# A change to a kernel

A Trainium2 kernel in raw Bass. Each change is traced through the code before it is run; then its result is given, and at the end why.

## The inputs

From the reference program:

~~~python
kernel_name = 'mk_seq_preln_d1_jaxref_r8_a8cc95'
~~~

The reference program's inputs, by name, type and shape:

~~~text
L0_attn_x: float32 [1, 2048, 256]
L0_attn_w_qkv: float32 [384, 256]
L0_attn_w_proj: float32 [256, 256]
L0_attn_q_gain: float32 [16]
L0_ffn_w_router: float32 [256, 8]
L0_ffn_w1: float32 [8, 256, 176]
L0_ffn_w2: float32 [8, 176, 256]
L0_ffn_w3: float32 [8, 256, 176]
L0_ffn_ws1: float32 [256, 352]
L0_ffn_ws2: float32 [352, 256]
L0_ffn_ws3: float32 [256, 352]
~~~

## The kernel

This version passes the check below. Parts that the changes do not touch are left out, as marked.

~~~python
from contextlib import ExitStack
import numpy as np
import concourse.bass as bass
from concourse import mybir
ALU = mybir.AluOpType
ACT = mybir.ActivationFunctionType
AX = mybir.AxisListType.X
F32 = mybir.dt.float32
F32R = mybir.dt.float32r
BF16 = mybir.dt.bfloat16
I32 = mybir.dt.int32
P = 128
T = 2048
D = 256
KD = D // P
NT = T // P
CH = 512
TPC = CH // P
NC = T // CH
NH, NKV, HD = 16, 4, 16
HPG = NH // NKV
QKV = (NH + 2 * NKV) * HD
HS = HPG + 1
QPROD = (0, 0, 0, 1, 1, 2)
KPROD = (0, 1, 2, 0, 1, 0)
KW = len(QPROD) * HD + 2
VW = 32
GROUP = 128
E, F, FS = 8, 176, 352
FI = P // E
ME = F // FI
M_TILES = ME + -(-FS // P)
FALL = E * F + FS
RMS_EPS = 1.1920929e-07
LN_EPS = 1e-05
SCALE = HD ** -0.5
NPB = 4
NSB = 3
LAG = 2
UNITS = [(j, kt) for j in range(NC) for kt in range(TPC * (j + 1))]
NU = len(UNITS)
LAST_OF = [max(u for u, (c, _) in enumerate(UNITS) if c == j) for j in range(NC)]
RPC = 3
ROUNDS = RPC * NC
PIECES = [("up", 0, k, part) for k in range(KD) for part in range(3)]
PIECES += [("down", m0, m1) for m0, m1 in ((0, 4), (4, 8), (8, ME), (ME, M_TILES))]
PIECES += [("up", 1, k, part) for k in range(KD) for part in range(3)]
PIECE_COLS = 4 * D
NEXT_ROUNDS = {26 + r: [("round", 1, r)] for r in range(ROUNDS - 2)}
NEXT_ROUNDS[NU - 1] = [("round", 1, r) for r in (ROUNDS - 2, ROUNDS - 1)]
FIRST_GROUP = {
    1: [("round", 0, r) for r in range(RPC, 2 * RPC)], 4: [("out", 0, 0)],
    8: [("round", 0, 6), ("round", 0, 7)], 9: [("round", 0, 8)], 12: [("out", 0, 1)],
    15: [("round", 0, 9)], 16: [("round", 0, 10)], 17: [("round", 0, 11)], 24: [("out", 0, 2)],
    **{30 + r: [("round", 1, r)] for r in range(ROUNDS - 3)},
    NU - 1: [("round", 1, r) for r in range(ROUNDS - 3, ROUNDS)],
}
MID_GROUP = {1: [("out", 1, 3)], 4: [("out", 0, 0)], 12: [("out", 0, 1)], 24: [("out", 0, 2)], **NEXT_ROUNDS}
LAST_GROUP = {
    1: [("out", 1, 3)], 4: [("out", 0, 0)], 2: [("weights",)], 12: [("out", 0, 1)],
    16: [("step", 0)], 18: [("step", 1)], 20: [("step", 2)], 21: [("step", 3)], 24: [("out", 0, 2)],
    28: [("step", 4)], 30: [("step", 5)], 32: [("step", 6)], 34: [("step", 7)], 36: [("step", 8)],
    NU - 1: [("out", 0, 3)],
}
STEPS = 9
STEP_AT = {1: 0, 3: 1, 4: 2, 5: 3, 8: 4, 10: 5, 11: 6, 13: 7, 14: 8}
def uses(schedule):
    return sum(len(v) for v in schedule.values())
X_FIRST = RPC
X_MID = X_FIRST + uses(FIRST_GROUP)
X_LAST = X_MID + (NKV - 2) * uses(MID_GROUP)
X_FFN = X_LAST + uses(LAST_GROUP)
def tile_rows(m):
    return P if m < M_TILES - 1 else FALL - (M_TILES - 1) * P
def first_col(u):
    j, kt = UNITS[u]
    return max(0, kt - TPC * j) * P
def on_diagonal(u):
    j, kt = UNITS[u]
    return kt >= TPC * j
def build(nc, x, w_qkv, w_proj, q_gain, w_router, w1, w2, w3, ws1, ws2, ws3, rope_cos, rope_sin, out):
    x_t = x.rearrange("a (t p) d -> (a p) t d", p=P)
    out_t = out.rearrange("a (t p) d -> (a p) t d", p=P)
    with ExitStack() as ctx:
        def sb(name, shape, dt, where=ctx):
            return where.enter_context(nc.sbuf_tensor(name, shape, dt))
        def sem(name):
            return ctx.enter_context(nc.semaphore(name))
# ... lines 89 to 108 left out
        o_sb = sb("o_sb", [P, CH], F32)
        rec = sb("rec", [P, TPC, HPG], F32)
        attn = ExitStack()
        qT = sb("qT", [KW, 2, HPG, T], BF16, attn)
        kT = sb("kT", [KW, 2, T], BF16, attn)
        prob = sb("prob", [P, NPB, HPG, CH], F32, attn)
        attn.close()
        ffn = ExitStack()
# ... lines 117 to 130 left out
        ffn.close()
        sb("hold_attention", [P, (2 * HPG * T + 2 * T) // 2 + NPB * HPG * CH], F32)
        prep = ExitStack()
        qkv = sb("qkv", [P, NT, QKV], F32, prep)
# ... lines 135 to 138 left out
        part1 = sb("part1", [P, NT, HS, HD], BF16, prep)
        part2 = sb("part2", [P, NT, HS, HD], BF16, prep)
        x_sb = sb("x_sb", [P, NT, D], F32, prep)
        xT_hi = sb("xT_hi", [P, 2, KD, CH], F32R, prep)
        xT_lo = sb("xT_lo", [P, 2, KD, CH], F32R, prep)
        tern = sb("tern", [P, 2, 3, D], BF16, prep)
        wload = sb("wload", [P, 2, 3, D], F32, prep)
        wb_proj = sb("wb_proj", [P, 2 * D], BF16, prep)
        prep.close()
        w1_hi = sb("w1_hi", [P, KD, FALL], F32R)
        w1_lo = sb("w1_lo", [P, KD, FALL], F32R)
        w3_hi = sb("w3_hi", [P, KD, FALL], F32R)
        w3_lo = sb("w3_lo", [P, KD, FALL], F32R)
        w2_hi = sb("w2_hi", [P, M_TILES, D], F32R)
        w2_lo = sb("w2_lo", [P, M_TILES, D], F32R)
        stage = sb("stage", [P, 2, PIECE_COLS], F32)
        xc_hi = sb("xc_hi", [P, KD, CH], F32R)
        xc_lo = sb("xc_lo", [P, KD, CH], F32R)
        sc = sb("sc", [P, 6, TPC, E], F32)
        comb_b = sb("comb_b", [P, CH], F32)
        ps = ctx.enter_context(nc.psum_tensor("ps", [P, 8, CH], F32))
        O_BANK, X_BANK = 6, 7
        xb = ps[:, X_BANK, :].bitcast(BF16)
        ld_w = [sem("ld_w_qkv"), sem("ld_w_proj")]
        ld_x = [sem(f"ld_x{c}") for c in range(NC)]
        ld_small = sem("ld_small")
        ld_stage = [sem("ld_stage0"), sem("ld_stage1")]
        ld_res = sem("ld_res")
        st_out = sem("st_out")
        consts = sem("consts")
        pool_passed = sem("pool_passed")
        dve_passed = sem("dve_passed")
        vseq = sem("vseq")
        wb_ready = sem("wb_ready")
        sign_ready = sem("sign_ready")
        tern_ready = sem("tern_ready")
        ternT = sem("ternT")
        wT_ready = sem("wT_ready")
        aff_ready = sem("aff_ready")
        xn_ready = sem("xn_ready")
        xT_psum = sem("xT_psum")
        xT_hi_ready = sem("xT_hi_ready")
        xT_lo_ready = sem("xT_lo_ready")
        qkv_psum = sem("qkv_psum")
        qkv_ready = sem("qkv_ready")
        stack_ready = sem("stack_ready")
        x_full = sem("x_full")
        x_free = sem("x_free")
        v_ready = sem("v_ready")
        s_ready = sem("s_ready")
        exp_done = sem("exp_done")
        mask_done = sem("mask_done")
        pv_done = sem("pv_done")
        o_copied = sem("o_copied")
        piece_done = sem("piece_done")
        ys_ready = sem("ys_ready")
        yT_hi_ready = sem("yT_hi_ready")
        x2_ready = sem("x2_ready")
        xc_hi_ready = sem("xc_hi_ready")
        logit_ready = sem("logit_ready")
        score_ready = sem("score_ready")
        comb_ready = sem("comb_ready")
        in_hi_ready = sem("in_hi_ready")
        in_lo_ready = sem("in_lo_ready")
        h1_ready = sem("h1_ready")
        h3_ready = sem("h3_ready")
        silc_ready = sem("silc_ready")
        sil_ready = sem("sil_ready")
        hid_ready = sem("hid_ready")
        hid_hi_ready = sem("hid_hi_ready")
# ... lines 209 to 211 left out
        def filled(j, m):
            return M_TILES * j + m + 3
        def reusable(j, m):
            return M_TILES * j + m + 1
        def step_use(j, n):
            if isinstance(j, int) and j == 0:
                return X_LAST + [v for u in sorted(LAST_GROUP) for v in LAST_GROUP[u]].index(("step", n)) + 1
            return X_FFN + STEPS * (j - 1) + n + 1
        def line(ap):
            return ap.rearrange("p t h d -> p (t h d)")
        def weight_parts(n, size):
            wb = (line(part1[:]), wb_proj[:])[n]
            mag = (line(wk_a[:]), wload[:, 0, :, :].rearrange("p r d -> p (r d)"))[n]
            sign = wload[:, n, :, :].rearrange("p r d -> p (r d)")
            return wb[:, 0:size], mag[:, 0:size], sign[:, 0:size]
        block = ctx.enter_context(nc.Block())
        @block.sync
        def _(sp):
            sp.sem_inc(st_out, 16)
            sp.dma_start(x_sb[:, 0:TPC, :], x_t[:, 0:TPC, :]).then_inc(ld_x[0], 16)
            sp.dma_start(wload[:, 0, :, :], w_qkv.rearrange("(r p) d -> p r d", p=P)).then_inc(ld_w[0], 16)
            for c in range(1, NC):
                sp.dma_start(x_sb[:, TPC * c:TPC * (c + 1), :], x_t[:, TPC * c:TPC * (c + 1), :]).then_inc(ld_x[c], 16)
            sp.dma_start(gain[:], q_gain.partition_broadcast(P)).then_inc(ld_small, 16)
            sp.dma_start(wr_f[:], w_router.rearrange("(k p) e -> p k e", p=P)).then_inc(ld_small, 16)
            sp.dma_start(cos_sb[:], rope_cos.rearrange("(t p) d -> p t d", p=P)).then_inc(ld_small, 16)
            sp.dma_start(sin_sb[:], rope_sin.rearrange("(t p) d -> p t d", p=P)).then_inc(ld_small, 16)
            sp.dma_start(wload[:, 1, 0:2, :], w_proj.rearrange("(r p) d -> p r d", p=P)).then_inc(ld_w[1], 16)
            sp.wait_ge(s_ready, 2 * NU * (NKV - 1))
            sp.dma_start(res[:], x_t[:, 0:TPC, :]).then_inc(ld_res, 16)
            sp.wait_ge(x_free, X_LAST)
            for n, piece in enumerate(PIECES):
                if n >= 2:
                    sp.wait_ge(piece_done, n - 1)
                buf, done = stage[:, n % 2, :], ld_stage[n % 2]
                if piece[0] == "up":
                    _, w, k, part = piece
                    rows = slice(k * P, (k + 1) * P)
                    if part < 2:
                        e0, e1 = part * E // 2, (part + 1) * E // 2
                        sp.dma_start(buf[:, 0:(e1 - e0) * F].rearrange("p (e f) -> p e f", f=F),
                                     (w1, w3)[w][e0:e1, rows, :].rearrange("e d f -> d e f")).then_inc(done, 16)
                    else:
                        sp.dma_start(buf[:, 0:FS], (ws1, ws3)[w][rows, :]).then_inc(done, 16)
                elif piece[2] <= ME:
                    _, m0, m1 = piece
                    for e in range(E):
                        sp.dma_start(
                            buf[FI * e:FI * (e + 1), 0:(m1 - m0) * D].rearrange("i (m d) -> i m d", d=D),
                            w2[e, m0 * FI:m1 * FI, :].rearrange("(m i) d -> i m d", i=FI)).then_inc(done, 16)
                else:
                    for m in range(ME, M_TILES):
                        r, o = tile_rows(m), (m - ME) * D
                        sp.dma_start(buf[0:r, o:o + D], ws2[(m - ME) * P:(m - ME) * P + r, :]).then_inc(done, 16)
            def store(j):
                sp.wait_ge(of_ready, j + 2)
                sp.dma_start(out_t[:, bass.ds(j * TPC, TPC), :], o_f[:]).then_inc(st_out, 16)
            with sp.Fori(0, NC - 1) as j:
                sp.wait_ge(x_free, step_use(j, 3))
                sp.dma_start(res[:], x_t[:, bass.ds((j + 1) * TPC, TPC), :]).then_inc(ld_res, 16)
                store(j)
            store(NC - 1)
            sp.wait_ge(st_out, 16 * (NC + 1))
        @block.gpsimd
        def _(pool):
            nc.gpsimd.memset(ident[:], 0.0).then_inc(consts, 1)
            nc.gpsimd.memset(ident_b[:], 0.0).then_inc(consts, 1)
            nc.gpsimd.memset(below[:], 1.0).then_inc(consts, 1)
            nc.gpsimd.memset(spread[:], 1.0).then_inc(consts, 1)
            nc.gpsimd.memset(v_sb[:], 0.0).then_inc(consts, 1)
            nc.gpsimd.memset(stack[:, :, HPG, KW - 2:KW], 1.0).then_inc(consts, 1)
            pool.wait_ge(consts, 6)
            nc.gpsimd.memset(v_sb[:, :, HD:HD + 1], 1.0).then_inc(consts, 1)
            for t in (ident, ident_b):
                nc.gpsimd.affine_select(out=t[:], in_=t[:], compare_op=ALU.not_equal, fill=1.0, base=0,
                                        pattern=[[-1, P]], channel_multiplier=1).then_inc(consts, 1)
            nc.gpsimd.affine_select(out=below[:], in_=below[:], compare_op=ALU.is_gt, fill=0.0, base=0,
                                    pattern=[[1, E], [-1, E]], channel_multiplier=0).then_inc(consts, 1)
            nc.gpsimd.affine_select(out=spread[:], in_=spread[:], compare_op=ALU.is_ge, fill=0.0, base=0,
                                    pattern=[[1, P]], channel_multiplier=-FI).then_inc(consts, 1)
            pool.wait_ge(consts, 11)
            nc.gpsimd.affine_select(out=spread[:], in_=spread[:], compare_op=ALU.is_ge, fill=0.0, base=FI - 1,
                                    pattern=[[-1, P]], channel_multiplier=FI).then_inc(consts, 1)
            pool.wait_ge(aff_ready, NC)
            for c in range(1, NC):
                for t in range(TPC * c, TPC * (c + 1)):
                    ins = nc.gpsimd.tensor_scalar(x_sb[:, t, :], x_sb[:, t, :], x_aff[:, 0, t:t + 1],
                                                  x_aff[:, 1, t:t + 1], ALU.mult, ALU.add)
                ins.then_inc(xn_ready, 1)
            with pool.Fori(0, NKV) as g:
                for u in range(NU):
                    if on_diagonal(u):
                        pool.wait_ge(exp_done, NSB + 2 * NU * g + 2 * (u + 1))
                        pool.sem_inc(pool_passed, 1)
                        c0 = first_col(u)
                        t = prob[:, u % NPB, :, c0:c0 + P]
                        nc.gpsimd.affine_select(out=t, in_=t, compare_op=ALU.is_ge, fill=0.0, base=0,
                                                pattern=[[0, HPG], [1, P]], channel_multiplier=-1
                                                ).then_inc(mask_done, 1)
            with pool.Fori(0, NC) as j:
                for m in range(ME):
                    pool.wait_ge(sil_ready, filled(j, m))
                    if m == 0:
                        pool.wait_ge(x_free, step_use(j, STEPS - 1))
                    pool.wait_ge(hid_ready, reusable(j, m))
                    nc.gpsimd.tensor_tensor(silc[:, m % 2, :], sil[:, m % 2, :], comb_b[:], ALU.mult
                                            ).then_inc(silc_ready, 1)
        @block.scalar
        def _(act):
            def normalise():
                act.wait_ge(aff_ready, 1)
                for t in range(TPC):
                    ins = nc.scalar.activation(x_sb[:, t, :], x_sb[:, t, :], ACT.Identity, bias=x_aff[:, 1, t:t + 1],
                                               scale=x_aff[:, 0, t:t + 1])
                ins.then_inc(xn_ready, 1)
            def high_part_x(c):
                act.wait_ge(xT_psum, c + 1)
                if c >= 2:
                    act.wait_ge(qkv_psum, TPC * (c - 1))
                nc.scalar.copy(xT_hi[:, c % 2], ps[:, 2 * (c % 2):2 * (c % 2) + 2, :]).then_inc(xT_hi_ready, 1)
            def take_qkv(c):
                for t in range(TPC * c, TPC * (c + 1)):
                    act.wait_ge(qkv_psum, t + 1)
                    nc.scalar.copy(qkv[:, t, :], ps[:, 4 + t % 3, 0:QKV]).then_inc(qkv_ready, 1)
            def magnitude_and_sign(n, size):
                wb, mag, sign = weight_parts(n, size)
                act.wait_ge(wb_ready, n + 1)
                nc.scalar.activation(mag, wb, ACT.Abs).then_inc(sign_ready, 1)
                nc.scalar.activation(sign, wb, ACT.Sign).then_inc(sign_ready, 1)
# ... lines 341 to 352 left out
            def exps(g, u):
                c0 = first_col(u)
                for hf in range(2):
                    n = 2 * u + hf
                    act.wait_ge(s_ready, 2 * NU * g + n + 1)
                    if hf == 0:
                        act.wait_ge(pv_done, NU * g + u + 1)
                    b = 2 * (n % NSB)
                    nc.scalar.activation(prob[:, u % NPB, 2 * hf:2 * hf + 2, c0:CH], ps[:, b:b + 2, c0:CH],
                                         ACT.Exp, scale=SCALE).then_inc(exp_done, 1)
            def high_part(n, j):
                act.wait_ge(x_full, step_use(j, n))
                if n < 2:
                    nc.scalar.copy(yT_hi[:, n % 2, :], ps[:, X_BANK, :]).then_inc(yT_hi_ready, 1)
                else:
                    if n == 4 and not (isinstance(j, int) and j == 0):
                        act.wait_ge(in_hi_ready, j)
                        act.wait_ge(in_lo_ready, j)
                    nc.scalar.copy(xc_hi[:, n % 2, :], ps[:, X_BANK, :]).then_inc(xc_hi_ready, 1)
            def step(n, j):
                if n in (0, 1, 4, 5):
                    high_part(n, j)
                if n == 6:
                    act.wait_ge(logit_ready, j + 1)
                    nc.scalar.activation(sc[:, 1], sc[:, 0], ACT.Exp, scale=-1.0).then_inc(score_ready, 1)
# ... lines 378 to 380 left out
            for u in range(NU):
                exps(NKV - 1, u)
                for kind, *args in LAST_GROUP.get(u - 2, ()):
                    if kind == "step":
                        step(args[0], 0)
            act.wait_ge(pv_done, NPB + NU * NKV)
            def hand_over(j):
                act.wait_ge(h3_ready, M_TILES * j + 1)
                act.wait_ge(xc_hi_ready, 2 * j + 2)
                nc.scalar.copy(xT2_hi[:], xc_hi[:].bitcast(F32)).then_inc(in_hi_ready, 1)
            def feed_forward(j, following):
                for m in range(M_TILES + 1):
                    if m < M_TILES:
                        r = tile_rows(m)
                        act.wait_ge(h1_ready, M_TILES * j + m + 1)
                        act.wait_ge(hid_ready, reusable(j, m))
                        nc.scalar.activation(sil[0:r, m % 2, :], ps[0:r, m % 2, :], ACT.Silu).then_inc(sil_ready, 1)
# ... lines 398 to 412 left out
        def _(dve):
            chain = {"n": 0, "base": 0}
            def link(ins):
                chain["n"] += 1
                ins.then_inc(vseq, 1)
                dve.wait_ge(vseq, chain["base"] + chain["n"])
            def looped(turn, per_turn):
                chain["before"] = chain["base"] + chain["n"]
                chain["base"], chain["n"] = chain["before"] + turn * per_turn, 0
            def loop_ends(turns, per_turn):
                assert chain["n"] == per_turn, (chain["n"], per_turn)
                chain["base"], chain["n"] = chain["before"] + turns * per_turn, 0
            V = nc.vector
            def rsqrt(n, src, mult, eps):
                a, i, y, t = (sm[:, q, 0:n] for q in (0, 1, 3, 2))
                link(V.tensor_scalar(a, src, mult, eps, ALU.mult, ALU.add))
                link(V.tensor_single_scalar(i.bitcast(I32), a.bitcast(I32), 1, ALU.logical_shift_right))
                link(V.tensor_scalar(y.bitcast(I32), i.bitcast(I32), -1.0, float(0x5f3759df), ALU.mult, ALU.add))
                for _ in range(3):
                    link(V.tensor_tensor(t, y, y, ALU.mult))
                    link(V.scalar_tensor_tensor(t, t, -0.5, a, ALU.mult, ALU.mult))
                    link(V.scalar_tensor_tensor(y, t, 1.5, y, ALU.add, ALU.mult))
                return y
            def round_weights(n, rows):
                dve.wait_ge(ld_w[n], 16)
                wb, _, _ = weight_parts(n, rows * D)
                V.tensor_copy(wb, wload[:, n, 0:rows, :].rearrange("p r d -> p (r d)")).then_inc(wb_ready, 1)
            def group_scales(n, rows):
                gr, size = rows * D // GROUP, rows * D
                _, mag, _ = weight_parts(n, size)
# ... lines 443 to 449 left out
                link(V.tensor_single_scalar(low, scale_b, 257.0 / 512.0, ALU.mult))
            def ternary(n, rows):
                gr, size = rows * D // GROUP, rows * D
                wb, mag, sign = weight_parts(n, size)
# ... lines 454 to 466 left out
                V.tensor_tensor(wt, wb, diff, ALU.add).then_inc(tern_ready, 1)
            def statistics_x(c0, c1):
                for c in range(c0, c1):
                    dve.wait_ge(ld_x[c], 16)
                    for t in range(TPC * c, TPC * (c + 1)):
                        ins = V.bn_stats(stats[:, t, :], x_sb[:, t, :])
                link(ins)
            def affine_x(c0, c1):
                t0, t1 = TPC * c0, TPC * c1
                for t in range(t0, t1):
                    ins = V.bn_aggr(mv[:, t, :], stats[:, t, :])
                link(ins)
                rs = rsqrt(t1 - t0, mv[:, t0:t1, 1], 1.0, LN_EPS)
                V.tensor_copy(x_aff[:, 0, t0:t1], rs)
                ins = V.scalar_tensor_tensor(x_aff[:, 1, t0:t1], mv[:, t0:t1, 0], -1.0, rs, ALU.mult, ALU.mult)
                ins.then_inc(aff_ready, c1 - c0)
            def low_part_x(c):
                dve.wait_ge(xT_hi_ready, c + 1)
                b = 2 * (c % 2)
                V.tensor_tensor(xT_lo[:, c % 2], ps[:, b:b + 2, :], xT_hi[:, c % 2].bitcast(F32), ALU.subtract
                                ).then_inc(xT_lo_ready, 1)
# ... lines 488 to 504 left out
            def norm_qk(g, t0, t1):
                nt = t1 - t0
                q = qkv[:, t0:t1, bass.ds(g * HPG * HD, HPG * HD)].rearrange("p t (h d) -> p t h d", d=HD)
                k = qkv[:, t0:t1, bass.ds(g * HD + NH * HD, HD)]
                a, b = wk_a[:, t0:t1], wk_b[:, t0:t1]
                V.tensor_tensor(a[:, :, 0:HPG, :], q, q, ALU.mult)
                link(V.tensor_tensor(a[:, :, HPG, :], k, k, ALU.mult))
                n = nt * HS
                link(V.tensor_reduce(sm[:, 4, 0:n], a.rearrange("p t h d -> p (t h) d"), AX, ALU.add))
                rs = rsqrt(n, sm[:, 4, 0:n], 1.0 / HD, RMS_EPS).rearrange("p (t h) -> p t h", h=HS)
                gq = gain[:, bass.ds(g * HPG, HPG)].unsqueeze(1).broadcast_to([P, nt, HPG])
                link(V.tensor_tensor(rs[:, :, 0:HPG], rs[:, :, 0:HPG], gq, ALU.mult))
                V.tensor_tensor(b[:, :, 0:HPG, :], q, rs[:, :, 0:HPG].unsqueeze(3).broadcast_to([P, nt, HPG, HD]),
                                ALU.mult)
                link(V.tensor_tensor(b[:, :, HPG, :], k, rs[:, :, HPG:HS].broadcast_to([P, nt, HD]), ALU.mult))
            def rotate(t0, t1):
                nt = t1 - t0
                a, b, c = wk_a[:, t0:t1], wk_b[:, t0:t1], wk_c[:, t0:t1]
                flat = lambda ap: ap.rearrange("p t h d -> p (t h d)")
                cos = cos_sb[:, t0:t1].unsqueeze(2).broadcast_to([P, nt, HS, HD])
                V.tensor_tensor(a, b, cos, ALU.mult)
                for to, frm in ((0, half), (half, 0)):
                    sin = sin_sb[:, t0:t1, to:to + half].unsqueeze(2).broadcast_to([P, nt, HS, half])
                    ins = V.tensor_tensor(c[:, :, :, to:to + half], b[:, :, :, frm:frm + half], sin, ALU.mult)
                link(ins)
                link(V.tensor_tensor(flat(b), flat(a), flat(c), ALU.add))
            def split(g, t0, t1):
                nt = t1 - t0
                a, b, c, p1, p2 = (z[:, t0:t1] for z in (wk_a, wk_b, wk_c, part1, part2))
                flat = lambda ap: ap.rearrange("p t h d -> p (t h d)")
                link(V.tensor_copy(flat(p1), flat(b)))
                link(V.tensor_tensor(flat(a), flat(b), flat(p1), ALU.subtract))
                link(V.tensor_copy(flat(p2), flat(a)))
                link(V.tensor_tensor(flat(c), flat(a), flat(p2), ALU.subtract))
                parts = (p1, p2, c)
                for n in range(len(QPROD)):
                    V.tensor_copy(stack[:, t0:t1, 0:HPG, n * HD:(n + 1) * HD], parts[QPROD[n]][:, :, 0:HPG, :])
                    V.tensor_copy(stack[:, t0:t1, HPG, n * HD:(n + 1) * HD], parts[KPROD[n]][:, :, HPG, :])
                for n in range(2):
                    s = shift_parts[:, n, bass.ds(g * HPG, HPG)].unsqueeze(1).broadcast_to([P, nt, HPG])
                    ins = V.tensor_copy(stack[:, t0:t1, 0:HPG, KW - 2 + n], s)
                ins.then_inc(stack_ready, 1)
            xuse = {"base": 0, "n": 0}
            def next_use():
                xuse["n"] += 1
                dve.wait_ge(x_full, xuse["base"] + xuse["n"])
            def take_rounds(par, r0, r1):
                for r in range(r0, r1):
                    next_use()
                    c, i = r // RPC, r % RPC
                    to = slice(c * CH, (c + 1) * CH)
                    if i < RPC - 1:
                        V.tensor_copy(qT[:, bass.ds(par, 1), 2 * i:2 * i + 2, to].rearrange("p a h c -> p (a h) c"),
                                      xb[0:KW, :].rearrange("p (h c) -> p h c", h=2)).then_inc(x_free, 1)
                    else:
                        V.tensor_copy(kT[:, bass.ds(par, 1), to].rearrange("p a c -> p (a c)"),
                                      xb[0:KW, 0:CH]).then_inc(x_free, 1)
            def values(g):
                dve.wait_ge(pv_done, NPB + NU * g)
                V.tensor_copy(v_sb[:, :, 0:HD], qkv[:, :, bass.ds(g * HD + (NH + NKV) * HD, HD)]
                              ).then_inc(v_ready, 1)
            def copy_output(g, j):
                dve.wait_ge(pv_done, NPB + NU * g + LAST_OF[j] + 1)
                V.tensor_copy(o_sb[:], ps[:, O_BANK, :]).then_inc(o_copied, 1)
            def take_output(g, j):
                next_use()
                o = ps[:, X_BANK, :].rearrange("p (t h d) -> p t h d", t=TPC, h=HPG)
                link(V.reciprocal(rec[:], o[:, :, :, HD]))
                for t in range(TPC):
                    ins = V.tensor_tensor(
                        y_sb[:, TPC * j + t, bass.ds(g * HPG * HD, HPG * HD)].rearrange("p (h d) -> p h d", d=HD),
                        o[:, t, :, 0:HD], rec[:, t, :].unsqueeze(2).broadcast_to([P, HPG, HD]), ALU.mult)
                ins.then_inc(x_free, 1)
            def output(g, j):
                copy_output(g, j)
                take_output(g, j)
# ... lines 581 to 591 left out
            for c in range(1, NC):
# ... lines 593 to 596 left out
                if c == 1:
                    norm_qk(0, 2 * TPC, NT)
                    output(0, 0)
                if c < NC - 1:
                    rotate(TPC * (c + 1), TPC * (c + 2))
                if c == 2:
                    output(0, 1)
            norm_qk(1, 0, NT)
            output(0, NC - 2)
            rotate(0, NT)
            split(1, 0, NT)
            take_rounds(1, 0, 4)
            group_scales(1, D // P)
            take_rounds(1, 4, 6)
            ternary(1, D // P)
            take_rounds(1, 6, ROUNDS - 3)
            copy_output(0, NC - 1)
            values(1)
            take_rounds(1, ROUNDS - 3, ROUNDS)
            assert xuse["n"] == X_MID, xuse
            PER_GROUP = 26
            with dve.Fori(1, NKV - 1) as g:
                looped(g - 1, PER_GROUP)
                xuse["base"], xuse["n"] = X_MID + (g - 1) * uses(MID_GROUP), 0
                take_output(g - 1, NC - 1)
                output(g, 0)
                norm_qk(g + 1, 0, NT)
                rotate(0, NT)
                output(g, 1)
                split(g + 1, 0, NT)
                output(g, 2)
                take_rounds((g + 1) % 2, 0, ROUNDS - 2)
                copy_output(g, NC - 1)
                values(g + 1)
                take_rounds((g + 1) % 2, ROUNDS - 2, ROUNDS)
                assert xuse["n"] == uses(MID_GROUP)
                loop_ends(NKV - 2, PER_GROUP)
            xuse["base"], xuse["n"] = X_LAST, 0
            def split_piece(n):
                loads = [1 if p[0] == "up" else E if p[2] <= ME else M_TILES - ME for p in PIECES]
                dve.wait_ge(ld_stage[n % 2], 16 * sum(loads[n % 2:n + 1:2]))
                buf = stage[:, n % 2, :]
                if PIECES[n][0] == "up":
                    _, w, k, part = PIECES[n]
                    hi, lo = ((w1_hi, w1_lo), (w3_hi, w3_lo))[w]
                    if part < 2:
                        he = E // 2
                        src = buf[:, 0:he * F].rearrange("p (e m i) -> p m e i", e=he, i=FI)
                        at = lambda z: z[:, k, 0:E * F].rearrange("p (m e i) -> p m e i", e=E, i=FI)[
                            :, :, part * he:(part + 1) * he]
                    else:
                        src = buf[:, 0:FS]
                        at = lambda z: z[:, k, E * F:FALL]
                    link(V.tensor_copy(at(hi), src))
                    ins = V.tensor_tensor(at(lo), src, at(hi).bitcast(F32), ALU.subtract)
                else:
                    _, m0, m1 = PIECES[n]
                    spans = [(P, m0, m1)] if m1 <= ME else [(P, m0, m1 - 1), (tile_rows(m1 - 1), m1 - 1, m1)]
                    for rows, a, b in spans:
                        src = buf[0:rows, (a - m0) * D:(b - m0) * D].rearrange("p (m d) -> p m d", d=D)
                        link(V.tensor_copy(w2_hi[0:rows, a:b, :], src))
                        ins = V.tensor_tensor(w2_lo[0:rows, a:b, :], src, w2_hi[0:rows, a:b, :].bitcast(F32),
                                              ALU.subtract)
                ins.then_inc(piece_done, 1)
            def rows_of(j):
                return y_sb[:, bass.ds(j * TPC, TPC), :]
            def statistics(rows):
                dve.sem_inc(dve_passed, 1)
                for t in range(TPC):
                    ins = V.bn_stats(stats[:, t, :], rows[:, t, :])
                link(ins)
                dve.sem_inc(dve_passed, 1)
                for t in range(TPC):
                    ins = V.bn_aggr(mv[:, t, :], stats[:, t, :])
                link(ins)
            def rms_y(j):
                for t in range(TPC):
                    ins = V.bn_stats(stats[:, t, :], rows_of(j)[:, t, :])
                link(ins)
                for t in range(TPC):
                    ins = V.bn_aggr(mv[:, t, :], stats[:, t, :])
                link(ins)
                ms = sm[:, 4, 0:TPC]
                link(V.tensor_tensor(ms, mv[:, 0:TPC, 0], mv[:, 0:TPC, 0], ALU.mult))
                link(V.tensor_tensor(ms, ms, mv[:, 0:TPC, 1], ALU.add))
                link(V.tensor_copy(y_scale[:, TPC * j:TPC * (j + 1)], rsqrt(TPC, ms, 1.0, RMS_EPS)))
            def scale_y(j):
                for t in range(TPC):
                    ins = V.tensor_tensor(ys[:, t, :], rows_of(j)[:, t, :],
                                          y_scale[:, bass.ds(j * TPC + t, 1)].broadcast_to([P, D]), ALU.mult)
                ins.then_inc(ys_ready, 1)
            def low_part(n, j):
                next_use()
                hi, lo, ready = (yT_hi, yT_lo, yT_hi_ready) if n < 2 else (xc_hi, xc_lo, xc_hi_ready)
                dve.wait_ge(ready, 2 * j + n % 2 + 1)
                V.tensor_tensor(lo[:, n % 2, :], ps[:, X_BANK, :], hi[:, n % 2, :].bitcast(F32), ALU.subtract
                                ).then_inc(x_free, 1)
            def add_residual(n, j):
                next_use()
                if n == 2:
                    dve.wait_ge(ld_res, 16 * j + 16)
                t0 = 2 * (n - 2)
                flat = lambda ap: ap.rearrange("p t d -> p (t d)")
                V.tensor_tensor(flat(rows_of(j)[:, t0:t0 + 2, :]), ps[:, X_BANK, :], flat(res[:, t0:t0 + 2, :]), ALU.add
                                ).then_inc(x_free, 1)
            def scale_x2(j):
                for t in range(TPC):
                    ins = V.tensor_scalar(ys[:, t, :], rows_of(j)[:, t, :], mv[:, t, 0:1], sm[:, 3, t:t + 1],
                                          ALU.subtract, ALU.mult)
                ins.then_inc(x2_ready, 1)
            def logits(j):
                next_use()
                lg = ps[:, X_BANK, 0:TPC * 2 * E].rearrange("p (t c e) -> p t e c", t=TPC, c=2)
                link(V.tensor_reduce(sc[:, 0], lg, AX, ALU.add))
                dve.sem_inc(x_free, 1)
                dve.sem_inc(logit_ready, 1)
            def combine(j):
                dve.wait_ge(score_ready, j + 1)
                s = sc[:, 2]
                link(V.tensor_single_scalar(s, sc[:, 1], 1.0, ALU.add))
                link(V.reciprocal(s, s))
                mine = s.unsqueeze(3).broadcast_to([P, TPC, E, E])
                other = s.unsqueeze(2).broadcast_to([P, TPC, E, E])
                V.tensor_tensor(cmp_[:, 0], other, mine, ALU.is_gt)
                link(V.tensor_tensor(cmp_[:, 1], other, mine, ALU.is_equal))
                link(V.tensor_tensor(cmp_[:, 1], cmp_[:, 1], below[:].unsqueeze(1).broadcast_to([P, TPC, E, E]),
                                     ALU.mult))
                link(V.tensor_tensor(cmp_[:, 0], cmp_[:, 0], cmp_[:, 1], ALU.add))
                link(V.tensor_reduce(sc[:, 3], cmp_[:, 0], AX, ALU.add))
                link(V.tensor_single_scalar(sc[:, 3], sc[:, 3], 1.5, ALU.is_lt))
                link(V.tensor_tensor(sc[:, 4], sc[:, 3], s, ALU.mult))
                link(V.tensor_reduce(sm[:, 4, 0:TPC], sc[:, 4], AX, ALU.add))
                link(V.reciprocal(sm[:, 4, 0:TPC], sm[:, 4, 0:TPC]))
                V.tensor_tensor(sc[:, 5], sc[:, 4], sm[:, 4, 0:TPC].unsqueeze(2).broadcast_to([P, TPC, E]),
                                ALU.mult).then_inc(comb_ready, 1)
            def take_combine(n, j):
                next_use()
                if n == 7:
                    V.tensor_copy(combT[:], ps[0:E, X_BANK, :]).then_inc(x_free, 1)
                else:
                    if not isinstance(j, int):
                        dve.wait_ge(silc_ready, ME * j)
                    V.tensor_copy(comb_b[:], ps[:, X_BANK, :]).then_inc(x_free, 1)
            def hand_over(j):
                dve.wait_ge(h3_ready, M_TILES * j + 1)
                V.tensor_copy(xT2_lo[:], xc_lo[:].bitcast(F32)).then_inc(in_lo_ready, 1)
            g = NKV - 1
            take_output(g - 1, NC - 1)
            next_use()
            V.tensor_copy(wpT[:].rearrange("p k c -> p (k c)"), xb[:, 0:KD * D]).then_inc(x_free, 1)
            output(g, 0)
            for n in range(5):
                split_piece(n)
            output(g, 1)
            rms_y(0)
            scale_y(0)
            low_part(0, 0)
            split_piece(5)
            split_piece(6)
            low_part(1, 0)
            split_piece(7)
            add_residual(2, 0)
            split_piece(8)
            add_residual(3, 0)
            split_piece(9)
            output(g, 2)
            dve.wait_ge(x_free, step_use(0, 3))
            statistics(rows_of(0))
            rsqrt(TPC, mv[:, 0:TPC, 1], 1.0, LN_EPS)
            scale_x2(0)
            rms_y(1)
            low_part(4, 0)
            split_piece(10)
            low_part(5, 0)
            split_piece(11)
            split_piece(12)
            logits(0)
            combine(0)
            take_combine(7, 0)
            split_piece(13)
            rms_y(2)
            take_combine(8, 0)
            split_piece(14)
            split_piece(15)
            output(g, 3)
            assert xuse["n"] == uses(LAST_GROUP)
            hand_over(0)
            dve.wait_ge(x_free, X_FFN)
            rms_y(3)
            def feed_forward(j, following):
                for m in range(M_TILES + 1):
                    if m < M_TILES:
                        r = tile_rows(m)
                        if m < ME:
                            dve.wait_ge(silc_ready, ME * j + m + 1)
                            a = silc[:, m % 2, :]
                        else:
                            dve.wait_ge(sil_ready, filled(j, m))
                            a = sil[0:r, m % 2, :]
                        dve.wait_ge(h3_ready, M_TILES * j + m + 2)
                        dve.wait_ge(hid_hi_ready, reusable(j, m))
                        dve.wait_ge(hid_lo_ready, reusable(j, m))
                        V.tensor_tensor(hid[0:r, m % 2, :], a, ps[0:r, 2 + m % 2, :], ALU.mult).then_inc(hid_ready, 1)
                    if m >= 1:
                        q = m - 1
                        r = tile_rows(q)
                        dve.wait_ge(hid_hi_ready, filled(j, q))
                        dve.wait_ge(down_done, reusable(j, q))
                        V.tensor_tensor(hid_lo[0:r, q % 2, :], hid[0:r, q % 2, :], hid_hi[0:r, q % 2, :].bitcast(F32),
                                        ALU.subtract).then_inc(hid_lo_ready, 1)
                    if not following:
                        continue
# ... lines 809 to 814 left out
                    elif m == 7:
                        rsqrt(TPC, mv[:, 0:TPC, 1], 1.0, LN_EPS)
                        scale_x2(i)
                    n = STEP_AT.get(m)
                    if n in (0, 1, 4, 5):
                        low_part(n, i)
                    elif n in (2, 3):
                        add_residual(n, i)
# ... lines 823 to 825 left out
                    elif n in (7, 8):
                        take_combine(n, i)
                if following:
                    hand_over(j + 1)
                dve.wait_ge(down_done, filled(j, M_TILES - 1))
                dve.wait_ge(st_out, 16 * j + 16)
                V.tensor_tensor(o_f[:].rearrange("p t d -> p (t d)"), ps[:, 4:6, :].rearrange("p b c -> p (b c)"),
                                rows_of(j).rearrange("p t d -> p (t d)"), ALU.add).then_inc(of_ready, 1)
            PER_CHUNK = 25
            with dve.Fori(0, NC - 1) as j:
                looped(j, PER_CHUNK)
                xuse["base"], xuse["n"] = X_FFN + STEPS * j, 0
# ... lines 838 to 841 left out
        def _(pe):
            M = nc.tensor.matmul
# ... lines 844 to 850 left out
            pe.wait_ge(consts, 12)
            def turn_ternary(n, rows):
                pe.wait_ge(tern_ready, n + 1)
                for k in range(KD):
                    for r in range(rows):
                        o = (k * rows + r) * P
                        ins = nc.tensor.transpose(xb[:, o:o + P], tern[:, n, r, k * P:(k + 1) * P], ident_b[:])
                return ins
# ... lines 859 to 893 left out
            def next_use():
                pe.wait_ge(x_free, xuse["base"] + xuse["n"])
                xuse["n"] += 1
            def turn_round(r, parts):
# ... lines 898 to 909 left out
            def scores(g, u, par):
                j, kt = UNITS[u]
                c0 = first_col(u)
                for hf in range(2):
                    n = 2 * u + hf
                    prev = n - NSB if n >= NSB else [q - 2 * NU for q in range(2 * NU) if q % NSB == n][-1]
                    pe.wait_ge(exp_done, NSB + 2 * NU * g + prev + 1)
                    for h in range(2 * hf, 2 * hf + 2):
                        ins = M(ps[:, 2 * (n % NSB) + h % 2, c0:CH],
# ... lines 919 to 923 left out
            def times_values(g, u):
# ... lines 925 to 930 left out
                if on_diagonal(u):
                    pe.wait_ge(mask_done, len(diagonal) * g + diagonal.index(u) + 1)
                else:
                    pe.wait_ge(exp_done, NSB + 2 * NU * g + 2 * (u + 1))
                for h in range(HPG):
                    ins = M(ps[VW * h:VW * (h + 1), O_BANK, c0:CH], v_sb[:, kt, :], prob[:, u % NPB, h, c0:CH],
# ... lines 937 to 939 left out
            def turn_output(g, j):
                pe.wait_ge(o_copied, NC * g + j + 2)
                next_use()
                for t in range(TPC):
                    ins = nc.tensor.transpose(ps[:, X_BANK, t * P:(t + 1) * P], o_sb[:, t * P:(t + 1) * P], ident[:])
                ins.then_inc(x_full, 1)
            def turn_half(src, k):
                for t in range(TPC):
                    ins = nc.tensor.transpose(ps[:, X_BANK, t * P:(t + 1) * P], src[:, t, k * P:(k + 1) * P], ident[:])
                ins.then_inc(x_full, 1)
# ... lines 950 to 1003 left out
            def attend(g, schedule, following, parts_next=None):
                for q in range(NU):
                    u = q + LAG
                    if u < NU:
                        if isinstance(g, int) and g == 0 and UNITS[u][1] == 0 and UNITS[u][0] > 0:
                            pe.wait_ge(x_free, xuse["base"] + xuse["n"])
                        scores(g, u, g % 2)
                    elif following:
                        if u == NU:
                            pe.wait_ge(x_free, xuse["base"] + xuse["n"])
                        scores(g + 1, u - NU, (g + 1) % 2)
                    times_values(g, q)
# ... lines 1016 to 1029 left out
            assert xuse["n"] == uses(LAST_GROUP)
            pe.wait_ge(piece_done, len(PIECES))
            def up(j, m):
                r = tile_rows(m)
                if m == 0:
                    pe.wait_ge(in_hi_ready, j + 1)
                    pe.wait_ge(in_lo_ready, j + 1)
                for hi, lo, bank, done in ((w1_hi, w1_lo, 0, h1_ready), (w3_hi, w3_lo, 2, h3_ready)):
                    pe.wait_ge(sil_ready if bank == 0 else hid_ready, reusable(j, m))
                    n = 0
                    for k in range(KD):
                        for w, a in ((hi, xT2_hi), (hi, xT2_lo), (lo, xT2_hi)):
                            ins = M(ps[0:r, bank + m % 2, :], w[:, k, m * P:m * P + r], a[:, k, :],
                                    start=(n == 0), stop=(n == 3 * KD - 1))
                            n += 1
                    ins.then_inc(done, 1)
            def down(j, m):
                r = tile_rows(m)
                if m == 0:
# ... lines 1049 to 1061 left out
            def feed_forward(j, following):
                for m in range(M_TILES + 2):
                    if m < M_TILES:
                        up(j, m)
                    if m >= 2:
                        down(j, m - 2)
                    if following and m in STEP_AT:
                        step(STEP_AT[m], j + 1)
# ... lines 1070 to 1073 left out
_INS = {
# ... lines 1075 to 1078 left out
FLOOR = 2.0 ** -27 * 1.34375
def rope_tables():
    inv = (np.float32(1.0) / np.float32(10000.0) ** (np.arange(0, HD, 2, dtype=np.float32) / np.float32(HD)))
    angle = np.outer(np.arange(T, dtype=np.float32), inv.astype(np.float32)).astype(np.float32)
    c, s = np.cos(angle).astype(np.float32), np.sin(angle).astype(np.float32)
    return np.concatenate([c, c], 1), np.concatenate([s, -s], 1)
def kernel(**inputs):
# ... lines 1086 to 1089 left out
    def give(name, a):
        a = np.ascontiguousarray(a)
        arrays[f"in_{name}"] = a
        args[name] = nc.dram_tensor(f"in_{name}", a.shape, mybir.dt.from_np(a.dtype), kind="ExternalInput").ap()
# ... lines 1094 to 1098 left out
    args["out"] = nc.dram_tensor("out", (1, T, D), F32, kind="ExternalOutput").ap()
# ... lines 1100 to 1103 left out
~~~

## The check

Each version is built for the chip and then run in the instruction-level simulator with its race detector on. The run must end, and the outputs must be finite and agree with the reference within bounds. A version can fail by a data race, a semaphore race, a deadlock, NaN or inf, wrong values, a read of memory that it has not written, or a refusal by the build. The simulator fills memory that was never written with NaN and refuses most reads of bytes that still belong to an earlier tile. The race detector takes semaphore waits and drains, with what follows from them, as order. Queue order serves between TensorE's matmuls and transposes, except in the row-tile case below; on another engine it does not order a compute instruction's write after an earlier compute instruction's read, whatever the distance. It also counts as data races, when nothing orders them, two engines on one PSUM bank and 32-partition quadrant, reads included; two matmuls from different row tiles of one tiling mode into one bank and quadrant; and two Pool instructions in which different Q7 cores both read or both write the same 16 partitions, the cores being counted from each operand's start partition. A wait on an engine's compute instruction covers its earlier compute instructions. Most reads of SBUF or PSUM bytes last written under another tensor's name are refused, padding included.

## Change 1, to the kernel above

~~~diff
--- before.py
+++ after.py
@@ -43,9 +43,10 @@
 RPC = 3
 ROUNDS = RPC * NC
 PIECES = [("up", 0, k, part) for k in range(KD) for part in range(3)]
-PIECES += [("down", m0, m1) for m0, m1 in ((0, 4), (4, 8), (8, ME), (ME, M_TILES))]
+PIECES += [("down", m0, m1) for m0, m1 in ((0, 3), (3, 6), (6, 9), (9, ME), (ME, M_TILES))]
 PIECES += [("up", 1, k, part) for k in range(KD) for part in range(3)]
-PIECE_COLS = 4 * D
+PIECE_COLS = 3 * D
+NST = 3
 NEXT_ROUNDS = {26 + r: [("round", 1, r)] for r in range(ROUNDS - 2)}
 NEXT_ROUNDS[NU - 1] = [("round", 1, r) for r in (ROUNDS - 2, ROUNDS - 1)]
 FIRST_GROUP = {
@@ -70,6 +71,7 @@
 X_MID = X_FIRST + uses(FIRST_GROUP)
 X_LAST = X_MID + (NKV - 2) * uses(MID_GROUP)
 X_FFN = X_LAST + uses(LAST_GROUP)
+LOW_PIECES = {3: range(0, 4), 11: range(4, 10), 23: range(10, len(PIECES))}
 def tile_rows(m):
     return P if m < M_TILES - 1 else FALL - (M_TILES - 1) * P
 def first_col(u):
@@ -151,7 +153,7 @@
         w3_lo = sb("w3_lo", [P, KD, FALL], F32R)
         w2_hi = sb("w2_hi", [P, M_TILES, D], F32R)
         w2_lo = sb("w2_lo", [P, M_TILES, D], F32R)
-        stage = sb("stage", [P, 2, PIECE_COLS], F32)
+        stage = sb("stage", [P, NST, PIECE_COLS], F32)
         xc_hi = sb("xc_hi", [P, KD, CH], F32R)
         xc_lo = sb("xc_lo", [P, KD, CH], F32R)
         sc = sb("sc", [P, 6, TPC, E], F32)
@@ -162,7 +164,7 @@
         ld_w = [sem("ld_w_qkv"), sem("ld_w_proj")]
         ld_x = [sem(f"ld_x{c}") for c in range(NC)]
         ld_small = sem("ld_small")
-        ld_stage = [sem("ld_stage0"), sem("ld_stage1")]
+        ld_stage = [sem(f"ld_stage{i}") for i in range(NST)]
         ld_res = sem("ld_res")
         st_out = sem("st_out")
         consts = sem("consts")
@@ -190,6 +192,7 @@
         mask_done = sem("mask_done")
         pv_done = sem("pv_done")
         o_copied = sem("o_copied")
+        piece_hi = sem("piece_hi")
         piece_done = sem("piece_done")
         ys_ready = sem("ys_ready")
         yT_hi_ready = sem("yT_hi_ready")
@@ -224,6 +227,21 @@
             mag = (line(wk_a[:]), wload[:, 0, :, :].rearrange("p r d -> p (r d)"))[n]
             sign = wload[:, n, :, :].rearrange("p r d -> p (r d)")
             return wb[:, 0:size], mag[:, 0:size], sign[:, 0:size]
+        def piece_parts(n):
+            buf = stage[:, n % NST, :]
+            if PIECES[n][0] == "up":
+                _, w, k, part = PIECES[n]
+                hi, lo = ((w1_hi, w1_lo), (w3_hi, w3_lo))[w]
+                if part == 2:
+                    return [(buf[:, 0:FS], hi[:, k, E * F:FALL], lo[:, k, E * F:FALL])]
+                he = E // 2
+                at = lambda z: z[:, k, 0:E * F].rearrange("p (m e i) -> p m e i", e=E, i=FI)[
+                    :, :, part * he:(part + 1) * he]
+                return [(buf[:, 0:he * F].rearrange("p (e m i) -> p m e i", e=he, i=FI), at(hi), at(lo))]
+            _, m0, m1 = PIECES[n]
+            spans = [(P, m0, m1)] if m1 <= ME else [(P, m0, m1 - 1), (tile_rows(m1 - 1), m1 - 1, m1)]
+            return [(buf[0:rows, (a - m0) * D:(b - m0) * D].rearrange("p (m d) -> p m d", d=D),
+                     w2_hi[0:rows, a:b, :], w2_lo[0:rows, a:b, :]) for rows, a, b in spans]
         block = ctx.enter_context(nc.Block())
         @block.sync
         def _(sp):
@@ -241,9 +259,9 @@
             sp.dma_start(res[:], x_t[:, 0:TPC, :]).then_inc(ld_res, 16)
             sp.wait_ge(x_free, X_LAST)
             for n, piece in enumerate(PIECES):
-                if n >= 2:
-                    sp.wait_ge(piece_done, n - 1)
-                buf, done = stage[:, n % 2, :], ld_stage[n % 2]
+                if n >= NST:
+                    sp.wait_ge(piece_done, n - NST + 1)
+                buf, done = stage[:, n % NST, :], ld_stage[n % NST]
                 if piece[0] == "up":
                     _, w, k, part = piece
                     rows = slice(k * P, (k + 1) * P)
@@ -298,16 +316,27 @@
                     ins = nc.gpsimd.tensor_scalar(x_sb[:, t, :], x_sb[:, t, :], x_aff[:, 0, t:t + 1],
                                                   x_aff[:, 1, t:t + 1], ALU.mult, ALU.add)
                 ins.then_inc(xn_ready, 1)
-            with pool.Fori(0, NKV) as g:
+            def mask(g, u):
+                pool.wait_ge(exp_done, NSB + 2 * NU * g + 2 * (u + 1))
+                pool.sem_inc(pool_passed, 1)
+                c0 = first_col(u)
+                t = prob[:, u % NPB, :, c0:c0 + P]
+                nc.gpsimd.affine_select(out=t, in_=t, compare_op=ALU.is_ge, fill=0.0, base=0,
+                                        pattern=[[0, HPG], [1, P]], channel_multiplier=-1).then_inc(mask_done, 1)
+            def low_piece(n):
+                pool.wait_ge(piece_hi, n + 1)
+                for src, hi, lo in piece_parts(n):
+                    ins = nc.gpsimd.tensor_tensor(lo, src, hi.bitcast(F32), ALU.subtract)
+                ins.then_inc(piece_done, 1)
+            with pool.Fori(0, NKV - 1) as g:
                 for u in range(NU):
                     if on_diagonal(u):
-                        pool.wait_ge(exp_done, NSB + 2 * NU * g + 2 * (u + 1))
-                        pool.sem_inc(pool_passed, 1)
-                        c0 = first_col(u)
-                        t = prob[:, u % NPB, :, c0:c0 + P]
-                        nc.gpsimd.affine_select(out=t, in_=t, compare_op=ALU.is_ge, fill=0.0, base=0,
-                                                pattern=[[0, HPG], [1, P]], channel_multiplier=-1
-                                                ).then_inc(mask_done, 1)
+                        mask(g, u)
+            for u in range(NU):
+                if on_diagonal(u):
+                    mask(NKV - 1, u)
+                for n in LOW_PIECES.get(u, ()):
+                    low_piece(n)
             with pool.Fori(0, NC) as j:
                 for m in range(ME):
                     pool.wait_ge(sil_ready, filled(j, m))
@@ -621,8 +650,8 @@
                 take_output(g - 1, NC - 1)
                 output(g, 0)
                 norm_qk(g + 1, 0, NT)
+                output(g, 1)
                 rotate(0, NT)
-                output(g, 1)
                 split(g + 1, 0, NT)
                 output(g, 2)
                 take_rounds((g + 1) % 2, 0, ROUNDS - 2)
@@ -632,32 +661,12 @@
                 assert xuse["n"] == uses(MID_GROUP)
                 loop_ends(NKV - 2, PER_GROUP)
             xuse["base"], xuse["n"] = X_LAST, 0
-            def split_piece(n):
+            def high_piece(n):
                 loads = [1 if p[0] == "up" else E if p[2] <= ME else M_TILES - ME for p in PIECES]
-                dve.wait_ge(ld_stage[n % 2], 16 * sum(loads[n % 2:n + 1:2]))
-                buf = stage[:, n % 2, :]
-                if PIECES[n][0] == "up":
-                    _, w, k, part = PIECES[n]
-                    hi, lo = ((w1_hi, w1_lo), (w3_hi, w3_lo))[w]
-                    if part < 2:
-                        he = E // 2
-                        src = buf[:, 0:he * F].rearrange("p (e m i) -> p m e i", e=he, i=FI)
-                        at = lambda z: z[:, k, 0:E * F].rearrange("p (m e i) -> p m e i", e=E, i=FI)[
-                            :, :, part * he:(part + 1) * he]
-                    else:
-                        src = buf[:, 0:FS]
-                        at = lambda z: z[:, k, E * F:FALL]
-                    link(V.tensor_copy(at(hi), src))
-                    ins = V.tensor_tensor(at(lo), src, at(hi).bitcast(F32), ALU.subtract)
-                else:
-                    _, m0, m1 = PIECES[n]
-                    spans = [(P, m0, m1)] if m1 <= ME else [(P, m0, m1 - 1), (tile_rows(m1 - 1), m1 - 1, m1)]
-                    for rows, a, b in spans:
-                        src = buf[0:rows, (a - m0) * D:(b - m0) * D].rearrange("p (m d) -> p m d", d=D)
-                        link(V.tensor_copy(w2_hi[0:rows, a:b, :], src))
-                        ins = V.tensor_tensor(w2_lo[0:rows, a:b, :], src, w2_hi[0:rows, a:b, :].bitcast(F32),
-                                              ALU.subtract)
-                ins.then_inc(piece_done, 1)
+                dve.wait_ge(ld_stage[n % NST], 16 * sum(loads[n % NST:n + 1:NST]))
+                for src, hi, _ in piece_parts(n):
+                    ins = V.tensor_copy(hi, src)
+                ins.then_inc(piece_hi, 1)
             def rows_of(j):
                 return y_sb[:, bass.ds(j * TPC, TPC), :]
             def statistics(rows):
@@ -745,39 +754,41 @@
             next_use()
             V.tensor_copy(wpT[:].rearrange("p k c -> p (k c)"), xb[:, 0:KD * D]).then_inc(x_free, 1)
             output(g, 0)
-            for n in range(5):
-                split_piece(n)
+            for n in range(4):
+                high_piece(n)
             output(g, 1)
+            high_piece(4)
+            high_piece(5)
             rms_y(0)
             scale_y(0)
+            high_piece(6)
             low_part(0, 0)
-            split_piece(5)
-            split_piece(6)
+            high_piece(7)
             low_part(1, 0)
-            split_piece(7)
+            high_piece(8)
             add_residual(2, 0)
-            split_piece(8)
             add_residual(3, 0)
-            split_piece(9)
+            high_piece(9)
             output(g, 2)
+            high_piece(10)
             dve.wait_ge(x_free, step_use(0, 3))
             statistics(rows_of(0))
             rsqrt(TPC, mv[:, 0:TPC, 1], 1.0, LN_EPS)
             scale_x2(0)
+            high_piece(11)
+            low_part(4, 0)
             rms_y(1)
-            low_part(4, 0)
-            split_piece(10)
+            high_piece(12)
             low_part(5, 0)
-            split_piece(11)
-            split_piece(12)
+            high_piece(13)
             logits(0)
             combine(0)
+            high_piece(14)
             take_combine(7, 0)
-            split_piece(13)
+            high_piece(15)
+            take_combine(8, 0)
+            high_piece(16)
             rms_y(2)
-            take_combine(8, 0)
-            split_piece(14)
-            split_piece(15)
             output(g, 3)
             assert xuse["n"] == uses(LAST_GROUP)
             hand_over(0)
~~~

### Trace

1. Hunks in order.
- `PIECES`: the "down" split becomes (0,3),(3,6),(6,9),(9,11),(11,14); `PIECE_COLS = 3 * D`; `NST = 3`.
- `LOW_PIECES`: unit index to piece ranges.
- `stage`: [P, 3, 768] instead of [P, 2, 1024]; `ld_stage`: three semaphores; new semaphore `piece_hi`.
- `piece_parts(n)`: a shared generator of (src, hi, lo) operands.
- SP: ring of three, `sp.wait_ge(piece_done, n - NST + 1)`.
- Pool: `mask`, `low_piece`; the group loop runs NKV-1 turns, then the last group is unrolled with low pieces between masks.
- DVE, middle groups: `output(g, 1)` moves ahead of `rotate`.
- DVE, last group: `split_piece` becomes `high_piece` (copy only, increments `piece_hi`), in new places.

2. Piece shapes. F=176, FI=16, ME=11, M_TILES=14, so PIECES has 6+5+6=17 entries. The widest are 704 columns for an expert "up" part, 352 for the shared part, and 768 for a three-tile "down" piece. All fit in 768. The ranges 0..3, 4..9, 10..16 cover all 17 pieces, and DVE lists high 0..16 in order. `pe.wait_ge(piece_done, len(PIECES))` therefore has its 17 increments, if all of them can run.

3. Space. `stage` goes from 2·1024·4 = 8192 to 3·768·4 = 9216 bytes per partition, +1024. Several allocations are left out, so the total cannot be formed. The growth is small.

4. Stage ring. For n=3, SP waits piece_done >= 1; for n=8, >= 6; for n=16, >= 14. Could a load overwrite a slot still being read by DVE? `low_piece(n)` waits `piece_hi, n + 1`, which follows the DVE copy's completion, and only then increments `piece_done`. Both readers of slot n%3 are finished. Each slot has its own load semaphore, and `16 * sum(loads[n % NST:n + 1:NST])` sums exactly that slot's loads. No race here.

5. Is the Pool operation legal and its data ready? `tensor_tensor(lo, src, hi.bitcast(F32), ALU.subtract)` has only SBUF operands. The Trainium skill forbids Pool PSUM, and none is used. For two spans (piece 10), `piece_hi` rides on the second copy; a wait on it covers the first too. All operands start at partition 0, so the Q7 core mapping is uniform. The removed `link` between hi copy and subtraction is replaced by the `piece_hi` wait across engines. Later `link` calls count from `chain`, and both count and increment disappear together, so `vseq` stays consistent.

6. Middle groups. `output(g, 1)` before `rotate` keeps the order of X-bank uses. `norm_qk` ends with a `link`, so `wk_b` is ready for `rotate`, while `output` touches `o_sb`, `rec`, `y_sb`. The `link` count stays 26. Could the earlier wait block? `copy_output` needs pv_done for u=11; scores and values of the group do not depend on `rotate` for the next group before `take_rounds`. It closes.

7. Unit numbers for the last group. UNITS gives j=0 as u 0..3, j=1 as 4..11, j=2 as 12..23, j=3 as 24..39. Diagonals are 0..3, 8..11, 20..23, 36..39. The Pool's order is therefore: masks 0..3, low 0..3, masks 8..11, low 4..9, masks 20..23, low 10..16, masks 36..39. Pool's queue is in order, so a wait in a low piece holds every later mask.

8. First trip: low 0..3 after mask 3. It needs high 0..3. DVE reaches these after `output(g, 0)`, which needs pv_done for u=3 (masks 0..3 done) and the X use at key 4. PE can run q=0..4 without mask 8. Load 3 needs piece_done 1, which low 0 gives after high 0. No cycle.

9. Middle trip: low 4..9 after mask 11. Can high 9 be reached before mask 20? DVE order after `output(g, 1)` is high 4, high 5, rms_y(0), scale_y(0), high 6, `low_part(0, 0)`, high 7, `low_part(1, 0)`, high 8, `add_residual(2, 0)`, `add_residual(3, 0)`, `high_piece(9)`.
Each of `low_part` and `add_residual` begins with `next_use()`, waiting on `x_full`. LAST_GROUP places step 0 at 16, step 1 at 18, step 2 at 20, step 3 at 21. Steps 0 and 1 can run: values of 12..18 are off the diagonal and need no mask.

10. Where is step 3 on PE? In `attend` each trip q issues `scores`, then `times_values(g, q)`. The lines that run the schedule are left out. The order can still be bounded: ACT takes the same keys with `LAST_GROUP.get(u - 2, ())` after exps(u), that is at q=u-2. A lead of two trips would put ("out", 0, 0), key 4, at q=2, ahead of the values of u=3 that it needs, and ("out", 0, 3) sits at NU-1. So key 21 is handled no earlier than after `times_values(g, 20)`.

11. Values of u=20: j=2, kt=8, TPC*j=8, so `on_diagonal(20)` is true. PE waits `pe.wait_ge(mask_done, len(diagonal) * g + diagonal.index(u) + 1)` = 16·3+8+1 = 57. The three looped groups give 48 and masks 0..3, 8..11 of the last give 8, in all 56. The 57th is `mask(3, 20)`, behind `low_piece(9)` on Pool.

12. The chain closes. `low_piece(9)` waits piece_hi >= 10. That is incremented by `high_piece(9)`, behind `add_residual(3, 0)`, which waits the `x_full` of step 3. PE raises it only after `times_values(3, 20)`, which waits mask_done 57, which Pool issues only after `low_piece(9)`. Could another increment stand in? `piece_hi` is raised only by `high_piece`, `mask_done` only by `mask`, and the x_full count that `step_use(0, 3)` names is the step 3 use itself. None can. Before the change, masks did not queue behind piece work, so this cycle is new.

13. Last trip, low 10..16 after mask 23, the same question. High 16 follows `take_combine(8, 0)`, whose step 8 is at key 36, and `times_values(36)` is on the diagonal. If the schedule at 36 comes after those values, mask 36 would be stuck behind low 16: a second cycle of the same kind, never reached.

14. Weighing. Buffer rotation, operand legality and `vseq` counts show no fault. The cycle in step 12 rests on program order on four waits and holds on every timing, so it is met before any output is stored. The forecast is a hang in the last attention group: Pool at piece_hi 10, DVE at x_full for step 3, PE at mask_done 57.

Verdict before the run: it deadlocks (chance of passing: 4 in 100).

### Result

The version deadlocked.

~~~text
DeadlockException: Deadlock detected!
simulate(): machine quiescent with 41 timeline(s) still parked — deadlock:
  core 0 I-1071: parked on SemWait { wait: SyncWait { sync_type: semaphore, id: 132, ant_name: Some("s_ready"), wait_mode: sem_ge_imm, wait_value: Some(287), wait_reg: None }, receive_overhead_ns: 4 }
  core 0 I-118: parked on SemWait { wait: SyncWait { sync_type: semaphore, id: 138, ant_name: Some("piece_done"), wait_mode: sem_ge_imm, wait_value: Some(10), wait_reg: None }, receive_overhead_ns: 0 }
  core 0 I-2449: parked on SemWait { wait: SyncWait { sync_type: semaphore, id: 129, ant_name: Some("x_full"), wait_mode: sem_ge_imm, wait_value: Some(66), wait_reg: None }, receive_overhead_ns: 11 }
  core 0 I-328: parked on SemWait { wait: SyncWait { sync_type: semaphore, id: 137, ant_name: Some("piece_hi"), wait_mode: sem_ge_imm, wait_value: Some(10), wait_reg: None }, receive_overhead_ns: 35 }
  core 0 I-5666: parked on SemWait { wait: SyncWait { sync_type: semaphore, id: 134, ant_name: Some("mask_done"), wait_mode: sem_ge_imm, wait_value: Some(57), wait_reg: None }, receive_overhead_ns: 29 }
[cut]
~~~

## Trying a fix

Steps 11 and 12 found this: Pool waits piece_hi 10, PE mask_done 57. DVE's x_full 66 is X_LAST 59 plus 7, step 2, one use before the step named. Piece 9 must follow mask 21 or later; step 13's piece 16 must follow mask 36. The message is cut.

~~~diff
--- before.py
+++ after.py
@@ -72,5 +72,5 @@
 X_LAST = X_MID + (NKV - 2) * uses(MID_GROUP)
 X_FFN = X_LAST + uses(LAST_GROUP)
-LOW_PIECES = {3: range(0, 4), 11: range(4, 10), 23: range(10, len(PIECES))}
+LOW_PIECES = {3: range(0, 4), 11: range(4, 9), 23: range(9, 16), NU - 1: range(16, len(PIECES))}
 def tile_rows(m):
     return P if m < M_TILES - 1 else FALL - (M_TILES - 1) * P
~~~

Pieces 4 to 8 need only steps 0 and 1, before mask 20. Pieces 9 to 15 need steps up to 7, key 34, likely before the values of unit 36. Piece 16 waits behind no mask. Load 12 needs low piece 9, now after mask 23, while DVE reaches output(g, 2) without it. All 17 piece_done increments remain. A race hidden by the hang, around piece_hi or memory reused by the weights, is the main risk; it looks small. Chance of passing: 85 in 100.

The patched version passed the check.

The patched version passes, so the cycle is gone; it was not run on a chip. The patch cures the fault and keeps the subtractions on Pool: `low_piece(9)` now follows mask 23, and `low_piece(16)` the last mask. "Piece 16 waits behind no mask" is false: it stands behind mask 39, and no mask stands behind it. The first result shows only that piece 9 must follow mask 20; that it must follow mask 21, and piece 16 mask 36, rests on left-out lines. No run tested piece 16's move alone.

## Why change 1 failed

The deciding rule is in the code: Pool takes its instructions in program order, so a wait in `low_piece` holds every later mask, and none of those later masks may be needed to satisfy it. The Trainium skill's PSUM page says that the GpSimdE and VectorE queues are strict FIFO, so a chip would hang too (not run). In the passing kernel `split_piece` did the subtraction on DVE, so no mask queued behind it.

The trace in hindsight. Steps 11 and 12 decided it. Step 14 is false in "DVE at x_full for step 3": DVE stopped one use sooner, in `add_residual(2, 0)`; the use of step 3 is 67. The chain of step 12 through step 3 holds as well, so a cure had to clear both uses. Step 14 also miscounts in "four waits": the cycle of step 12 has three.

Step 10 rested on left-out lines of `attend`, bounded by keys 4 and NU-1. The first result bears it out for key 20, which also comes after the values of its unit.

The second cycle of step 13 was never reached, and the patched version has no place for it. Whether key 36 comes after `times_values` of unit 36 stays unseen.

To carry over. When work moves onto an in-order queue that also feeds another engine, follow each new wait back through the producer's program order. Check that it does not depend on an item placed later in that same queue.
